# A change to a kernel

A Trainium2 kernel in raw Bass. Each change is traced through the code before it is run; then its result is given, and at the end why.

## The inputs

From the reference program:

~~~python
kernel_name = 'mk_seq_preln_d1_jaxref_r4_e9fa6a'
~~~

The reference program's inputs, by name, type and shape:

~~~text
L0_attn_x: float32 [2, 2048, 256]
L0_attn_Wq: float32 [256, 256]
L0_attn_bq: float32 [256]
L0_attn_Wk: float32 [256, 256]
L0_attn_bk: float32 [256]
L0_attn_Wv: float32 [256, 256]
L0_attn_bv: float32 [256]
L0_attn_Wo: float32 [256, 256]
L0_attn_bo: float32 [256]
L0_ffn_rW1: float32 [256, 512]
L0_ffn_rb1: float32 [512]
L0_ffn_rW2: float32 [512, 4]
L0_ffn_rb2: float32 [4]
L0_ffn_We1: float32 [4, 256, 1024]
L0_ffn_be1: float32 [4, 1024]
L0_ffn_We2: float32 [4, 1024, 256]
L0_ffn_be2: float32 [4, 256]
~~~

## The kernel

This version passes the check below. Parts that the changes do not touch are left out, as marked.

~~~python
from contextlib import ExitStack
import numpy as np
import concourse.bass as bass
from concourse import mybir
F32 = mybir.dt.float32
F32R = mybir.dt.float32r
BF16 = mybir.dt.bfloat16
ALU = mybir.AluOpType
ACT = mybir.ActivationFunctionType
AXIS = mybir.AxisListType
P = 128
BATCH, SEQ, DIM = 2, 2048, 256
HEADS = 16
HD = DIM // HEADS
TOKENS = BATCH * SEQ
TILES = TOKENS // P
BT = 4
BLOCK = BT * P
BLOCKS = TOKENS // BLOCK
BPS = SEQ // BLOCK
ST = SEQ // P
KD = DIM // P
NHEADS = BATCH * HEADS
EXPERTS, HIDDEN, RHID = 4, 1024, 512
MH = HIDDEN // P
MR = RHID // P
JUMP, LOCAL_STRENGTH, WINDOW, EPS = 0.6, 0.4, 3, 1e-10
LN_EPS = 1e-5
PIECES = 2
Q_ROWS, K_ROWS = (0, 1, 0), (0, 0, 1)
STACK = HD * len(Q_ROWS)
SROWS = STACK + PIECES
ROW_TILES = 2
ROW_TILE = P // ROW_TILES
SPLIT = SEQ // ROW_TILES
STACK_ROWS = ROW_TILE + SROWS
STACK_DMAS = 2 * ROW_TILES * len(Q_ROWS)
WIN = P + 2 * WINDOW
BAND = BT * WIN + 2 * WINDOW
LOOK = 20
SHIFT_AT = 13
QUAD = 32
def ds(start, size):
    return bass.ds(start, size)
def twice(engine, pairs, body):
    with engine.Fori(0, pairs - 1) as i:
        body(i, False)
    body(pairs - 1, True)
def wait_apart(engine, count, sem, value, held, held_value):
    if isinstance(value, int):
        engine.wait_ge(sem, value)
    else:
        engine.reg_mov(count, value)
        engine.wait_ge(held, held_value)
        engine.wait_ge(sem, count)
def load_stack(sp, dram, which, rows, stack, n, split, signal):
    for h in range(ROW_TILES):
        toks = slice(h * SPLIT, (h + 1) * SPLIT) if split else slice(0, SEQ)
        for j, c in enumerate(rows):
            row = h * ROW_TILE + j * HD
            sp.dma_start(stack[row:row + HD, :].bitcast(F32),
                         dram["qk_pieces"][which, ds(n, 1), :, c, toks].squeeze(0)).then_inc(signal, 16)
def load_max(sp, dram, q_stack, k_stack, n, signal):
    load_stack(sp, dram, 0, Q_ROWS, q_stack, n, False, signal)
    load_stack(sp, dram, 1, K_ROWS, k_stack, n, True, signal)
def load_score(sp, dram, q_stack, k_stack, n, signal):
    load_stack(sp, dram, 0, Q_ROWS, q_stack, n, True, signal)
    load_stack(sp, dram, 1, K_ROWS, k_stack, n, False, signal)
def project(nc, ctx, dram, keep):
    def sb(name, shape, dt=F32):
        return ctx.enter_context(nc.sbuf_tensor(name, shape, dt))
    def sem(name):
        return ctx.enter_context(nc.semaphore(name))
# ... lines 74 to 84 left out
    psum = ctx.enter_context(nc.psum_tensor("psum_project", [P, 8, BLOCK], F32))
    ps_t = psum[:, 0:2, :]
    ps_qk = [psum[:, 4 + j, :] for j in range(2 * KD)]
    QK = 2 * KD
# ... lines 89 to 96 left out
    def peeled(engine, body):
        body(0, True, False)
        with engine.Fori(1, pairs - 1) as i:
            body(i, False, False)
        body(pairs - 1, False, True)
# ... lines 102 to 104 left out
        def load_x(n, u):
            sp.dma_start(x_sb[:, ds(n * BT, BT), :],
                         dram["x"].rearrange("(n p) f -> p n f", p=P)[:, ds(n * BT, BT), :]).then_inc(x_in[u], 16)
        def load_w(n, signal):
            sp.dma_start(w[n][:], dram[f"w{n}T"].rearrange("(k p) n -> p k n", p=P)).then_inc(signal, 16)
# ... lines 110 to 140 left out
    def _(pool):
        nc.gpsimd.memset(half[:], -0.5).then_inc(pool_set, 1)
        nc.gpsimd.memset(v_sb[:, :, 0, :], 0.0).then_inc(pool_set, 1)
        nc.gpsimd.memset(v_sb[:, :, ST + 1, :], 0.0).then_inc(pool_set, 1)
        pool.wait_ge(pool_set, 3)
        with pool.Fori(0, pairs) as i:
            for u in range(2):
                pool.wait_ge(var_ready, 2 * i + u + 1)
                nc.gpsimd.tensor_tensor(rstd[u][:], var[u][:], half[:], ALU.pow).then_inc(rstd_ready, 1)
    @block.vector
    def _(dve):
        count = dve.alloc_register("project_count")
        def statistics(i, u):
            n = 2 * i + u
            wait_apart(dve, count, x_in[u], 16 * (i + 1), pool_set, 1)
            for t in range(BT):
                last = nc.vector.bn_stats(stats[u][:, t, :], x_sb[:, ds(n * BT + t, 1), :].squeeze(1))
            last.then_inc(stats_done, 1)
            wait_apart(dve, count, stats_done, n + 1, pool_set, 1)
            for t in range(BT):
                last = nc.vector.bn_aggr(mv[u][:, t, :], stats[u][:, t, :])
            last.then_inc(mv_done, 1)
            dve.wait_ge(mv_done, n + 1)
            nc.vector.tensor_scalar_add(var[u][:], mv[u][:, :, 1], LN_EPS).then_inc(var_ready, 1)
        def normalise(i, u):
            n = 2 * i + u
            dve.wait_ge(rstd_ready, n + 1)
            if not (isinstance(n, int) and n < 2):
                dve.wait_ge(t_ready, n - 1)
            for t in range(BT):
                last = nc.vector.tensor_scalar(xn[u][:, t, :], x_sb[:, ds(n * BT + t, 1), :].squeeze(1),
                                               mv[u][:, t, 0:1], rstd[u][:, t:t + 1], ALU.subtract, ALU.mult)
            last.then_inc(xn_ready, 1)
        def split_qk(n, u, meanwhile):
            for j in range(QK):
                if j == 1:
                    meanwhile()
                piece = pieces[u][:, j // KD, j % KD, :, :]
                dve.wait_ge(piece_hi, QK * n + j + 1)
                nc.vector.scalar_tensor_tensor(piece[:, 1, :], ps_qk[j], bias_qk[:, j // KD, j % KD:j % KD + 1],
                                               piece[:, 0, :].bitcast(F32), ALU.add, ALU.subtract
                                               ).then_inc(piece_lo, 1)
# ... lines 183 to 187 left out
        def body(i, first, last):
            for u in range(2):
                if last:
                    split_qk(2 * i + u, u, lambda: None)
                else:
                    statistics(i + 1, u)
                    split_qk(2 * i + u, u, lambda: normalise(i + 1, u))
# ... lines 195 to 197 left out
        def copy_T(n):
            act.wait_ge(t_ready, n + 1)
            nc.scalar.activation(xnT[:, ds(n, 1), :, :].squeeze(1), ps_t, ACT.Copy).then_inc(xnT_ready, 1)
        copy_T(0)
        act.wait_ge(biases_in, 16 * 5)
        def body(i, first, last):
            for u in range(2):
                n = 2 * i + u
                if not first:
                    act.wait_ge(stored[u], 16 * QK * i)
                for j in range(QK):
                    if j == KD and not (last and u):
                        copy_T(n + 1)
                    act.wait_ge(qk_ready, QK * n + j + 1)
                    nc.scalar.activation(pieces[u][:, j // KD, j % KD, 0, :], ps_qk[j], ACT.Identity,
                                         bias=bias_qk[:, j // KD, j % KD:j % KD + 1]).then_inc(piece_hi, 1)
# ... lines 214 to 216 left out
        def transposes(n, u):
            pe.wait_ge(xn_ready, n + 1)
            if not (isinstance(n, int) and n == 0):
                pe.wait_ge(xnT_ready, n)
            for k in range(KD):
                for t in range(BT):
                    last = nc.tensor.transpose(ps_t[:, k, t * P:(t + 1) * P],
                                               xn[u][:, t, k * P:(k + 1) * P], ident[:])
            last.then_inc(t_ready, 1)
# ... lines 226 to 245 left out
def attend(nc, ctx, dram, keep):
    def sb(name, shape, dt=F32):
        return ctx.enter_context(nc.sbuf_tensor(name, shape, dt))
    def sem(name):
        return ctx.enter_context(nc.semaphore(name))
# ... lines 251 to 268 left out
    psum = ctx.enter_context(nc.psum_tensor("psum_attend", [P, 8, BLOCK], F32))
# ... lines 270 to 274 left out
    CH = BPS
    CHUNKS = (0, 2, 1, 3)
    SHIFT_DMAS = PIECES * ROW_TILES
# ... lines 278 to 287 left out
    s_ready, exp_done = sem("s_ready"), sem("exp_done")
# ... lines 289 to 292 left out
    tok_used = sem("tok_used")
    pairs = NHEADS // 2
    PV_OPEN = 2
    SCORE_ONES = 2 * ROW_TILES
    POOL_SET = SCORE_ONES + 2
    VB = 2
    BANKS = VB * BLOCKS
    SHIFT_HALF = 2 * (ST + 1) + 1
    def v_tiles_before(half):
        return half * TILES // (2 * LOOK)
    BANKS_BEFORE_SHIFT = v_tiles_before(SHIFT_HALF) // 2
    def v_tiles(b, vb):
        return v_sb[:, ds((b // BPS) * HEADS, HEADS), ds(1 + (b % BPS) * BT + 2 * vb, 2), :].rearrange(
            "p h t d -> p t h d")
    block = ctx.enter_context(nc.Block())
    @block.sync
    def _(sp):
        def load_shift(m, u):
            sp.wait_ge(shift_copied, m + 1)
            for h in range(ROW_TILES):
                for c in range(PIECES):
                    row, first = h * ROW_TILE + STACK + c, c * ST + h * ST // ROW_TILES
                    sp.dma_start(score_q[u][row:row + 1, :].bitcast(F32).rearrange("o (t q) -> o t q", q=P),
                                 shift_row[first:first + ST // ROW_TILES, :].bitcast(F32)).then_inc(shift_in[u], 16)
        load_max(sp, dram, max_q[1], max_k[1], 1, max_in[1])
        sp.wait_ge(ones_set, SCORE_ONES)
        load_score(sp, dram, score_q[0], score_k[0], 0, score_in[0])
        load_score(sp, dram, score_q[1], score_k[1], 1, score_in[1])
        for dst, src in ((w_o[:], dram["woT"].rearrange("(k p) n -> p k n", p=P)),
                         (w_r1[:], dram["rW1"].rearrange("(k p) n -> p k n", p=P)),
                         (w_r2[:], dram["rW2"].rearrange("(k p) n -> p k n", p=P)),
                         (b_r1[:], dram["rb1"]),
                         (bias_o[:], dram["bo"].rearrange("(o f) -> o f", o=1).partition_broadcast(P))):
            sp.dma_start(dst, src).then_inc(route_in, 16)
        load_shift(0, 0)
        def body(i, last):
            for u in range(2):
                n = 2 * i + u
                if not last:
                    sp.wait_ge(m_ready, 2 * ST * (n + 1))
                    load_max(sp, dram, max_q[u], max_k[u], n + 2, max_in[u])
                if not (last and u):
                    load_shift(n + 1, 1 - u)
                if not last:
                    sp.wait_ge(s_ready, CH * ST * (n + 1))
                    load_score(sp, dram, score_q[u], score_k[u], n + 2, score_in[u])
        twice(sp, pairs, body)
    @block.gpsimd
    def _(pool):
        for u in range(2):
            for h in range(ROW_TILES):
                row = h * ROW_TILE
                nc.gpsimd.memset(score_k[u][row + QUAD:row + SROWS, :].bitcast(F32), 1.0).then_inc(ones_set, 1)
                pool.wait_ge(ones_set, ROW_TILES * u + h + 1)
        for u in range(2):
            nc.gpsimd.memset(v_ones[u][:], 1.0).then_inc(ones_set, 1)
            pool.wait_ge(ones_set, SCORE_ONES + u + 1)
        nc.gpsimd.memset(heads_sb[:], 1.0).then_inc(o_copied, 1)
        pool.wait_ge(o_copied, 1)
        def stage(n, u):
            nc.gpsimd.tensor_copy(v_ones[u][:, :, 0:HD], v_sb[:, ds(n, 1), 1:ST + 1, :].squeeze(1)
                                  ).then_inc(v_in, 1)
        def add_bias(b):
            for vb in range(VB):
                pool.wait_ge(v_copied, VB * b + vb + 1)
                nc.gpsimd.tensor_tensor(v_tiles(b, vb), v_tiles(b, vb),
                                        bias_v[:].rearrange("p (o h d) -> p o h d", o=1, d=HD)
                                        .broadcast_to([P, 2, HEADS, HD]), ALU.add).then_inc(v_biased, 1)
        with pool.Fori(0, BPS) as b:
            add_bias(b)
        pool.wait_ge(v_biased, VB * BPS)
        stage(0, 0)
        pool.wait_ge(v_in, 1)
        stage(1, 1)
        with pool.Fori(BPS, BLOCKS) as b:
            add_bias(b)
        pool.wait_ge(v_biased, VB * BLOCKS)
        pool.wait_ge(route_in, 16 * 5)
        nc.gpsimd.tensor_copy(w_r1_hi[:], w_r1[:]).then_inc(route_split, 1)
        pool.wait_ge(route_split, 1)
        nc.gpsimd.tensor_tensor(w_r1_lo[:], w_r1[:], w_r1_hi[:].bitcast(F32), ALU.subtract).then_inc(route_split, 1)
        pool.wait_ge(route_split, 2)
        nc.gpsimd.tensor_tensor(x_sb[:], x_sb[:], bias_o[:].unsqueeze(1).broadcast_to([P, TILES, DIM]),
                                ALU.add).then_inc(route_split, 1)
        pool.wait_ge(route_split, 3)
        with pool.Fori(0, pairs - 1) as i:
            for u in range(2):
                n = 2 * i + u
                pool.wait_ge(pv_done, ST * (n + 1) + PV_OPEN)
                pool.wait_ge(v_in, n + 2)
                stage(n + 2, u)
    @block.vector
    def _(dve):
        def maxima(g, t):
            for p in range(2):
                dve.wait_ge(m_ready, 2 * g + p + 1)
                nc.vector.tensor_reduce(part_max[:, t, p:p + 1], ps_m[p].rearrange("q b f -> q (b f)"),
                                        axis=AXIS.X, op=ALU.max).then_inc(m_read, 1)
        def split_shift(m):
            dve.wait_ge(m_read, 2 * ST * (m + 1))
            nc.vector.tensor_reduce(neg_max[:], part_max[:], axis=AXIS.X, op=ALU.max, negate=True
                                    ).then_inc(shift_step, 1)
            dve.wait_ge(shift_step, 2 * m + 1)
            if not isinstance(m, int) or m > 0:
                dve.wait_ge(shift_tr, m)
            nc.vector.tensor_copy(shift[:, 0, :], neg_max[:]).then_inc(shift_step, 1)
            dve.wait_ge(shift_step, 2 * m + 2)
            nc.vector.tensor_tensor(shift[:, 1, :], neg_max[:], shift[:, 0, :].bitcast(F32), ALU.subtract
                                    ).then_inc(shift_ready, 1)
        def normalise(n):
            tok = heads_tok[:].rearrange("p (c b e) -> p c b e", c=BT, b=BPS)
            inv = inv_sum[:].rearrange("p (c b) -> p c b", c=BT)
            dve.wait_ge(tok_copied, n + 1)
            nc.vector.reciprocal(inv, tok[:, :, :, HD]).then_inc(inv_ready, 1)
            dve.wait_ge(inv_ready, n + 1)
            out = o_sb[:, ds(n, 1), :, :].squeeze(1).rearrange("p (b c) d -> p c b d", c=BT)
            nc.vector.tensor_tensor(out, tok[:, :, :, 0:HD], inv.unsqueeze(3).broadcast_to([P, BT, BPS, HD]),
                                    ALU.mult).then_inc(tok_used, 1)
        for t in range(ST):
            maxima(t, t)
        split_shift(0)
        for t in range(LOOK - ST):
            maxima(ST + t, t)
        def body(i, last):
            for u in range(2):
                n = 2 * i + u
                for kb in range(ST):
                    ahead = kb + LOOK - ST
                    if not (last and u + ahead // ST > 0):
                        maxima(ST * (n + 1) + ahead, ahead % ST)
                    if kb == 1:
                        normalise(n)
                    if ahead == ST - 1 and not (last and u):
                        split_shift(n + 1)
        twice(dve, pairs, body)
        normalise(NHEADS)
    @block.scalar
    def _(act):
        act.sem_inc(pv_done, PV_OPEN)
        act.sem_inc(tok_used, 1)
        def exp(n, kb, c):
            j, chunk = CH * kb + c, CHUNKS[c]
            if c == 0:
                act.wait_ge(pv_done, ST * n + kb - 1 + PV_OPEN)
            act.wait_ge(s_ready, CH * ST * n + j + 1)
            nc.scalar.activation(probs[kb % 2][:, chunk * BLOCK:(chunk + 1) * BLOCK], ps_s[j % 3], ACT.Exp,
                                 scale=float(HD) ** -0.5).then_inc(exp_done, 1)
        def copy_shift(m):
            act.wait_ge(shift_tr, m + 1)
            nc.scalar.activation(shift_row[:], ps_shift, ACT.Copy).then_inc(shift_copied, 1)
        def copy_tok(n):
            act.wait_ge(tok_used, n + 1)
            act.wait_ge(o_tr, n + 1)
            nc.scalar.activation(heads_tok[:], ps_tr, ACT.Copy).then_inc(tok_copied, 1)
        def copy_v(b, vb):
            act.wait_ge(v_ready, VB * b + vb + 1)
            nc.scalar.activation(v_tiles(b, vb), ps_s[vb].rearrange("p (t h d) -> p t h d", t=2, d=HD), ACT.Copy
                                 ).then_inc(v_copied, 1)
        with act.Fori(0, BANKS_BEFORE_SHIFT // VB) as b:
            for vb in range(VB):
                copy_v(b, vb)
        for r in range(BANKS_BEFORE_SHIFT // VB * VB, BANKS):
            if r == BANKS_BEFORE_SHIFT:
                copy_shift(0)
            copy_v(r // VB, r % VB)
        for c in range(CH):
            exp(0, 0, c)
        def body(i, last):
            for u in range(2):
                n = 2 * i + u
                for kb in range(1, ST):
                    for c in range(CH):
                        if c == CH - 1 and kb == 1:
                            copy_tok(n)
                        if c == CH - 1 and kb == SHIFT_AT + 1 and not (last and u):
                            act.wait_ge(shift_in[u], 16 * SHIFT_DMAS * (i + 1))
                            copy_shift(n + 1)
                        exp(n, kb, c)
                if not (last and u):
                    for c in range(CH):
                        exp(n + 1, 0, c)
                act.wait_ge(o_tr, n + 1)
                act.wait_ge(pv_done, ST * (n + 1) + PV_OPEN)
                nc.scalar.activation(heads_sb[:], ps_o, ACT.Copy).then_inc(o_copied, 1)
        twice(act, pairs, body)
        copy_tok(NHEADS)
    @block.tensor
    def _(pe):
        count = pe.alloc_register("attend_count")
        def maxima(g, t, u, p):
            if not isinstance(g, int) or g > 0:
                pe.wait_ge(m_read, 2 * g + p - 1)
            for h in range(ROW_TILES):
                rows = slice(h * ROW_TILE, h * ROW_TILE + STACK)
                last = nc.tensor.matmul(ps_m[p][:, h, :], max_q[u][rows, t * P:(t + 1) * P],
                                        max_k[u][rows, p * BLOCK:(p + 1) * BLOCK], start=True, stop=True)
            last.then_inc(m_ready, 1)
        def scores(n, kb, u, c):
            j = CH * kb + c
            g = CH * ST * n + j
            used = g if j == 0 else g - 2
            if not isinstance(used, int) or used > 0:
                pe.wait_ge(exp_done, used)
            h, part = CHUNKS[c] // ROW_TILES, CHUNKS[c] % ROW_TILES
            rows = slice(h * ROW_TILE, h * ROW_TILE + SROWS)
            nc.tensor.matmul(ps_s[j % 3], score_k[u][rows, kb * P:(kb + 1) * P],
                             score_q[u][rows, part * BLOCK:(part + 1) * BLOCK], start=True, stop=True
                             ).then_inc(s_ready, 1)
        def values(n, kb, u):
            pe.wait_ge(exp_done, CH * (ST * n + kb + 1))
            if kb == 0:
                pe.wait_ge(o_copied, n + 1)
            for j in range(BPS):
                last = nc.tensor.matmul(ps_o[QUAD * j:QUAD * (j + 1), :], v_ones[u][:, kb, :],
                                        probs[kb % 2][:, j * BLOCK:(j + 1) * BLOCK],
                                        start=kb == 0, stop=kb == ST - 1)
            last.then_inc(pv_done, 1)
        def transpose_shift(m):
            wait_apart(pe, count, shift_ready, m + 1, ones_set, POOL_SET)
            nc.tensor.transpose(ps_shift, shift[:].rearrange("p c t -> p (c t)").bitcast(F32), ident[:]).then_inc(shift_tr, 1)
        def transpose_heads(n):
            pe.wait_ge(o_copied, n + 1)
            for c in range(BT):
                last = nc.tensor.transpose(ps_tr[:, c * P:(c + 1) * P], heads_sb[:, c * P:(c + 1) * P], ident[:])
            last.then_inc(o_tr, 1)
        def project_v(r, t):
            b, vb = r // VB, r % VB
            if t == 0 and r >= VB:
                pe.wait_ge(v_copied, r - VB + 1)
            toks = slice((2 * vb + t) * P, (2 * vb + t + 1) * P)
            for k in range(KD):
                last = nc.tensor.matmul(ps_s[vb][:, t * DIM:(t + 1) * DIM], xnT[:, b, k, toks], w_v[:, k, :],
                                        start=k == 0, stop=k == KD - 1)
            if t == 1:
                last.then_inc(v_ready, 1)
        for t in range(LOOK):
            if t == ST:
                pe.wait_ge(ones_set, POOL_SET)
                pe.wait_ge(max_in[1], 16 * STACK_DMAS)
            for p in range(2):
                half = 2 * t + p
                if half == SHIFT_HALF:
                    pe.wait_ge(m_read, 2 * (ST + 1))
                    transpose_shift(0)
                    pe.wait_ge(shift_copied, 1)
                maxima(t, t % ST, t // ST, p)
                for vt in range(v_tiles_before(half), v_tiles_before(half + 1)):
                    project_v(vt // 2, vt % 2)
        pe.wait_ge(v_copied, BANKS)
        pe.wait_ge(score_in[0], 16 * STACK_DMAS)
        pe.wait_ge(shift_in[0], 16 * SHIFT_DMAS)
        for c in range(CH):
            scores(0, 0, 0, c)
        def body(i, last):
            for u in range(2):
                n = 2 * i + u
                pe.wait_ge(v_in, n + 1)
                for kb in range(ST):
                    ahead = kb + LOOK - ST
                    g, mu = ST * (n + 1) + ahead, (u + 1 + ahead // ST) % 2
                    more_maxima = not (last and u + ahead // ST > 0)
                    more_scores = not (last and u == 1 and kb == ST - 1)
                    nxt = (n, kb + 1, u) if kb < ST - 1 else (n + 1, 0, 1 - u)
                    if ahead == ST and more_maxima:
                        pe.wait_ge(max_in[mu], 16 * STACK_DMAS * (i + 1 + u))
                    if kb == ST - 1 and more_scores:
                        pe.wait_ge(score_in[1 - u], 16 * STACK_DMAS * (i + 1 + u))
                        pe.wait_ge(shift_in[1 - u], 16 * SHIFT_DMAS * (i + 1 + u))
                    if more_scores:
                        scores(*nxt, 0)
                        scores(*nxt, 1)
                    if more_maxima:
                        maxima(g, ahead % ST, mu, 0)
                    if more_scores:
                        scores(*nxt, 2)
                        scores(*nxt, 3)
                    transposes = kb == 0 or (kb == SHIFT_AT and not (last and u))
                    if transposes:
                        pe.wait_ge(m_read, 2 * g if more_maxima else 2 * ST * NHEADS)
                        if kb == 0:
                            transpose_heads(n)
                        else:
                            transpose_shift(n + 1)
                        values(n, kb, u)
                    if more_maxima:
                        if kb == 0:
                            pe.wait_ge(tok_copied, n + 1)
                        if kb == SHIFT_AT:
                            pe.wait_ge(shift_copied, n + 2)
                        maxima(g, ahead % ST, mu, 1)
                    if not transposes:
                        values(n, kb, u)
        twice(pe, pairs, body)
        pe.wait_ge(tok_copied, NHEADS)
        transpose_heads(NHEADS)
def route(nc, ctx, dram, keep):
    def sb(name, shape, dt=F32):
        return ctx.enter_context(nc.sbuf_tensor(name, shape, dt))
    def sem(name):
        return ctx.enter_context(nc.semaphore(name))
    x_sb, v_sb, o_sb, ident, jump = (keep[n] for n in ("x", "v", "o", "ident", "jump"))
    xT_hi, xT_lo, logits = keep["xT_hi"], keep["xT_lo"], keep["logits"]
    w_o, w_r1_hi, w_r1_lo, w_r2, b_r1 = (keep[n] for n in ("w_o", "w_r1_hi", "w_r1_lo", "w_r2", "b_r1"))
    band = sb("band", [P, BAND])
    half = sb("half_route", [P, BT])
    o_st = sb("o_st", [P, BT, DIM])
    v_st = sb("v_st", [P, BT, DIM])
    v_halo = sb("v_halo", [P, DIM])
    attnT = sb("attnT", [P, KD, BLOCK])
    stats = sb("stats_route", [P, BT, 6])
    mv = sb("mv_route", [P, BT, 2])
    var = sb("var_route", [P, BT])
    rstd = sb("rstd_route", [P, BT])
    xn = sb("xn_route", [P, BT, DIM])
    rh = sb("rh", [P, MR, BLOCK])
    logitsT = sb("logitsT", [P, BLOCK])
    psum = ctx.enter_context(nc.psum_tensor("psum_route", [P, 8, BLOCK], F32))
    ps_a = [psum[:, 0, :], psum[:, 1, :]]
    ps_w = psum[:, 2:4, :]
    ps_t = psum[:, 4:6, :]
    ps_r = [psum[:, 6, :], psum[:, 7, :]]
    half_set = sem("half_set")
    band_in, staged = sem("band_in"), sem("staged")
    a_ready = [sem(f"a_ready{m}") for m in range(KD)]
    a_copied = [sem(f"a_copied{m}") for m in range(KD)]
    o_ready, residual = sem("o_ready"), sem("residual")
    stat_step, var_ready, rstd_ready = sem("stat_step"), sem("route_var"), sem("route_rstd")
    xn_ready, t_ready, hi_ready, lo_ready = (sem(n) for n in ("route_xn", "route_t", "hi_ready", "lo_ready"))
    r_ready = [sem(f"r_ready{m}") for m in range(MR)]
    rh_ready = [sem(f"rh_ready{m}") for m in range(MR)]
    lg_ready, lg_copied, lg_tr, lg_read = (sem(n) for n in ("lg_ready", "lg_copied", "lg_tr", "lg_read"))
    block = ctx.enter_context(nc.Block())
    def steps(engine, step, ahead):
        step(0)
        with engine.Fori(1, BLOCKS - ahead) as i:
            step(i)
        for i in range(BLOCKS - ahead, BLOCKS):
            step(i)
    def at_end(i, ahead):
        return isinstance(i, int) and i + ahead >= BLOCKS
    def at_start(i):
        return isinstance(i, int) and i == 0
    @block.sync
    def _(sp):
        sp.dma_start(band[:], dram["band"][0]).then_inc(band_in, 16)
        with sp.Fori(1, BLOCKS) as i:
            sp.wait_ge(a_ready[KD - 1], i)
            sp.dma_start(band[:], dram["band"][ds(i % BPS, 1)].squeeze(0)).then_inc(band_in, 16)
    @block.gpsimd
    def _(pool):
        nc.gpsimd.memset(half[:], -0.5).then_inc(half_set, 1)
        pool.wait_ge(half_set, 1)
        with pool.Fori(0, BLOCKS) as i:
            pool.wait_ge(var_ready, i + 1)
            nc.gpsimd.tensor_tensor(rstd[:], var[:], half[:], ALU.pow).then_inc(rstd_ready, 1)
    @block.scalar
    def _(act):
        def stage(i):
            heads, kt = (i // BPS) * HEADS, (i % BPS) * BT
            if not at_start(i):
                act.wait_ge(a_ready[KD - 1], i)
            def tiles(src, at, n):
                return src[:, ds(heads, HEADS), ds(at, n), :].rearrange("p h t d -> p t h d")
            def to(dst):
                return dst[:].rearrange("p t (h d) -> p t h d", d=HD)
            nc.scalar.activation(to(o_st), tiles(o_sb[:, 1:NHEADS + 1], kt, BT), ACT.Copy)
            nc.scalar.activation(to(v_st), tiles(v_sb, kt + 1, BT), ACT.Copy)
            for p0, p1, at in ((0, 64, kt + BT + 1), (64, 96, kt + BT + 1), (96, P, kt)):
                last = nc.scalar.activation(v_halo[p0:p1, :].rearrange("p (h d) -> p h d", d=HD),
                                            v_sb[p0:p1, ds(heads, HEADS), ds(at, 1), :].squeeze(2), ACT.Copy)
            last.then_inc(staged, 1)
        def copy_heads(i):
            for m in range(KD):
                act.wait_ge(a_ready[m], i + 1)
                if m == 0 and not at_start(i):
                    act.wait_ge(o_ready, i)
                nc.scalar.activation(attnT[:, m, :], ps_a[m], ACT.Copy).then_inc(a_copied[m], 1)
        def copy_hi(i):
            act.wait_ge(t_ready, i + 1)
            nc.scalar.activation(xT_hi[:, :, ds(i * BLOCK, BLOCK)], ps_t, ACT.Copy).then_inc(hi_ready, 1)
        def step(i):
            for m in range(MR):
                act.wait_ge(r_ready[m], i + 1)
                nc.scalar.activation(rh[:, m, :], ps_r[m % 2], ACT.Gelu, bias=b_r1[:, m:m + 1]
                                     ).then_inc(rh_ready[m], 1)
            if not at_end(i, 1):
                copy_hi(i + 1)
            act.wait_ge(lg_ready, i + 1)
            nc.scalar.activation(logitsT[:], ps_r[0], ACT.Copy).then_inc(lg_copied, 1)
            if not at_end(i, 3):
                stage(i + 3)
                copy_heads(i + 3)
        for i in range(3):
            stage(i)
            copy_heads(i)
            if i == 1:
                copy_hi(0)
        steps(act, step, 3)
    @block.vector
    def _(dve):
        count = dve.alloc_register("route_count")
        dve.wait_ge(half_set, 1)
        def read_logits(i):
            dve.wait_ge(lg_tr, i + 1)
            nc.vector.tensor_reduce(logits[:, ds(i * BT, BT), :],
                                    ps_r[1].rearrange("p (c j e) -> p c e j", c=BT, j=MR)[:, :, 0:EXPERTS, :],
                                    axis=AXIS.X, op=ALU.add).then_inc(lg_read, 1)
        def normalise(i):
            tiles = ds(i * BT, BT)
            dve.wait_ge(o_ready, i + 1)
            nc.vector.tensor_tensor(x_sb[:, tiles, :].rearrange("p t f -> p (t f)"),
                                    ps_w.rearrange("p b f -> p (b f)"),
                                    x_sb[:, tiles, :].rearrange("p t f -> p (t f)"), ALU.add).then_inc(residual, 1)
            wait_apart(dve, count, residual, i + 1, half_set, 1)
            for t in range(BT):
                last = nc.vector.bn_stats(stats[:, t, :], x_sb[:, ds(i * BT + t, 1), :].squeeze(1))
            last.then_inc(stat_step, 1)
            wait_apart(dve, count, stat_step, 2 * i + 1, half_set, 1)
            for t in range(BT):
                last = nc.vector.bn_aggr(mv[:, t, :], stats[:, t, :])
            last.then_inc(stat_step, 1)
            dve.wait_ge(stat_step, 2 * i + 2)
            nc.vector.tensor_scalar_add(var[:], mv[:, :, 1], LN_EPS).then_inc(var_ready, 1)
            if not at_start(i) and not (isinstance(i, int) and i == 1):
                read_logits(i - 2)
            dve.wait_ge(rstd_ready, i + 1)
            if not at_start(i):
                dve.wait_ge(t_ready, i)
            for t in range(BT):
                last = nc.vector.tensor_scalar(xn[:, t, :], x_sb[:, ds(i * BT + t, 1), :].squeeze(1),
                                               mv[:, t, 0:1], rstd[:, t:t + 1], ALU.subtract, ALU.mult)
            last.then_inc(xn_ready, 1)
        def step(i):
            cols = ds(i * BLOCK, BLOCK)
            dve.wait_ge(hi_ready, i + 1)
            nc.vector.tensor_tensor(xT_lo[:, :, cols], ps_t, xT_hi[:, :, cols].bitcast(F32), ALU.subtract
                                    ).then_inc(lo_ready, 1)
            if not at_end(i, 1):
                normalise(i + 1)
        normalise(0)
        steps(dve, step, 1)
        for i in range(BLOCKS - 2, BLOCKS):
            read_logits(i)
    @block.tensor
    def _(pe):
        def heads(i):
            pe.wait_ge(band_in, 16 * (i + 1))
            pe.wait_ge(staged, i + 1)
            for m in range(KD):
                if not at_start(i):
                    pe.wait_ge(a_copied[m], i)
                feats = slice(m * P, (m + 1) * P)
                for t in range(BT):
                    nc.tensor.matmul(ps_a[m][:, t * P:(t + 1) * P], o_st[:, t, feats], jump[:],
                                     start=t == 0, stop=False)
                for t in range(BT):
                    q0, q1 = max(0, t * P - WINDOW), min(BLOCK, (t + 1) * P + WINDOW)
                    c0 = t * WIN + q0 - (t * P - WINDOW)
                    nc.tensor.matmul(ps_a[m][:, q0:q1], v_st[:, t, feats], band[:, c0:c0 + q1 - q0],
                                     start=False, stop=False)
                for q0, c0 in ((0, BT * WIN), (BLOCK - WINDOW, BT * WIN + WINDOW)):
                    last = nc.tensor.matmul(ps_a[m][:, q0:q0 + WINDOW], v_halo[:, feats], band[:, c0:c0 + WINDOW],
                                            start=False, stop=q0 > 0)
                last.then_inc(a_ready[m], 1)
        def projection(i):
            for m in range(KD):
                pe.wait_ge(a_copied[m], i + 1)
            if not at_start(i):
                pe.wait_ge(residual, i)
            for t in range(BT):
                for k in range(KD):
                    last = nc.tensor.matmul(ps_w[:, t // 2, (t % 2) * DIM:(t % 2 + 1) * DIM],
                                            attnT[:, k, t * P:(t + 1) * P], w_o[:, k, :],
                                            start=k == 0, stop=k == KD - 1)
            last.then_inc(o_ready, 1)
        def transposes(i):
            pe.wait_ge(xn_ready, i + 1)
            if not at_start(i):
                pe.wait_ge(lo_ready, i)
            for k in range(KD):
                for t in range(BT):
                    last = nc.tensor.transpose(ps_t[:, k, t * P:(t + 1) * P], xn[:, t, k * P:(k + 1) * P], ident[:])
            last.then_inc(t_ready, 1)
        def router(i):
            pe.wait_ge(lo_ready, i + 1)
            cols = ds(i * BLOCK, BLOCK)
            for m in range(MR):
                if m == 0 and not at_start(i):
                    pe.wait_ge(lg_copied, i)
                elif m == 1 and not at_start(i):
                    pe.wait_ge(lg_read, i)
                elif m > 1:
# ... lines 785 to 792 left out
        def router_logits(i):
            for m in range(MR):
                pe.wait_ge(rh_ready[m], i + 1)
            for m in range(MR):
                last = nc.tensor.matmul(ps_r[0][m * QUAD:(m + 1) * QUAD, :], w_r2[:, m, :], rh[:, m, :],
                                        start=True, stop=True)
            last.then_inc(lg_ready, 1)
        def transpose_logits(i):
            pe.wait_ge(lg_copied, i + 1)
            for c in range(BT):
                last = nc.tensor.transpose(ps_r[1][:, c * P:(c + 1) * P], logitsT[:, c * P:(c + 1) * P], ident[:])
            last.then_inc(lg_tr, 1)
        def step(i):
            transposes(i)
            if not at_start(i):
                router_logits(i - 1)
            if not at_end(i, 1):
                projection(i + 1)
            if not at_start(i):
                transpose_logits(i - 1)
            if not at_end(i, 2):
                heads(i + 2)
            router(i)
# ... lines 816 to 821 left out
def experts(nc, ctx, dram, keep):
    def sb(name, shape, dt=F32):
        return ctx.enter_context(nc.sbuf_tensor(name, shape, dt))
    def sem(name):
        return ctx.enter_context(nc.semaphore(name))
    LAG, PS_H, H, HALVES, Y = 2, 4, 2, 4, 2
# ... lines 828 to 835 left out
    before = sb("before", [P, 2, EXPERTS, EXPERTS])
# ... lines 837 to 845 left out
    psum = ctx.enter_context(nc.psum_tensor("psum_experts", [P, 8, BLOCK], F32))
# ... lines 847 to 870 left out
    def _(sp):
        def all_partitions(name, pattern):
            return dram[name].rearrange(pattern, o=1).partition_broadcast(P)
# ... lines 874 to 884 left out
        for e in range(1, EXPERTS):
            if e == 1:
                sp.wait_ge(part_lo, CUT1 + CUT2)
            else:
                sp.wait_ge(lo_set, 2 * (e - 1))
            sp.dma_start(raw1[:], we1[e]).then_inc(raw_in, 16)
# ... lines 891 to 897 left out
    def _(pool):
        for e in range(1, EXPERTS):
            pool.wait_ge(raw_in, 32 * e)
            if e >= 2:
                pool.wait_ge(h_used, MH * BLOCKS * (e - 1) + HALVES)
            for n, (raw, w) in enumerate(((raw1, w1), (raw2, w2))):
                nc.gpsimd.tensor_copy(w[e % 2][0][:], raw[:]).then_inc(hi_set, 1)
                pool.wait_ge(hi_set, 2 * (e - 1) + n + 1)
                nc.gpsimd.tensor_tensor(w[e % 2][1][:], raw[:], w[e % 2][0][:].bitcast(F32), ALU.subtract
                                        ).then_inc(lo_set, 1)
                pool.wait_ge(lo_set, 2 * (e - 1) + n + 1)
# ... lines 909 to 911 left out
        def hi(c):
            raw, w_hi, w_lo = parts[c]
            act.wait_ge(part_in[c], 16)
            nc.scalar.activation(w_hi, raw, ACT.Copy).then_inc(part_hi, 1)
# ... lines 916 to 933 left out
        def gate_op(instruction):
            instruction.then_inc(gate_step, 1)
            done[0] += 1
            dve.wait_ge(gate_step, done[0])
        def lo(c):
            raw, w_hi, w_lo = parts[c]
            dve.wait_ge(part_hi, c + 1)
            nc.vector.tensor_tensor(w_lo, raw, w_hi.bitcast(F32), ALU.subtract).then_inc(part_lo, 1)
# ... lines 942 to 951 left out
        def halves(n, m):
            s = MH * n + m
            dve.wait_ge(h_used, s + 1)
            dve.wait_ge(gelu_done, s + 1 + PS_H)
            nc.vector.tensor_copy(h_hi[m % HALVES][:], h[m % H][:]).then_inc(hi_ready, 1)
            dve.wait_ge(hi_ready, s + 1)
            nc.vector.tensor_tensor(h_lo[m % HALVES][:], h[m % H][:], h_hi[m % HALVES][:].bitcast(F32),
                                    ALU.subtract).then_inc(lo_ready, 1)
# ... lines 960 to 992 left out
            def body(i, last):
                for u in range(2):
                    b = 2 * i + u
                    n = e * BLOCKS + b
                    for m in range(LAG, MH):
                        halves(n, m)
                    if not (last and u and e == EXPERTS - 1):
                        for m in range(LAG):
                            halves(n + 1, m)
                    accumulate(e, b, u)
# ... lines 1003 to 1007 left out
        def hidden(e, b, m):
            s = MH * (e * BLOCKS + b) + m
            pe.wait_ge(gelu_done, s + 1)
            feats, toks = slice(m * P, (m + 1) * P), ds(b * BLOCK, BLOCK)
            hi, lo = w1[e % 2]
            terms = [(w, xs, k) for w, xs in ((hi, xT_hi), (hi, xT_lo), (lo, xT_hi)) for k in range(KD)]
            for j, (w, xs, k) in enumerate(terms):
                last = nc.tensor.matmul(ps_h[m % PS_H], w[:, k, feats], xs[:, k, toks],
                                        start=j == 0, stop=j == len(terms) - 1)
            last.then_inc(h_ready, 1)
# ... lines 1018 to 1053 left out
def program(nc, dram):
    with ExitStack() as whole:
        def sb(name, shape, dt=F32):
            return whole.enter_context(nc.sbuf_tensor(name, shape, dt))
# ... lines 1058 to 1061 left out
        dram["qk_pieces"] = nc.dram_tensor("qk_pieces", (2, NHEADS, HD, PIECES, SEQ), F32, kind="Internal").ap()
        with ExitStack() as tokens:
            keep["v"] = tokens.enter_context(nc.sbuf_tensor("v_sb", [P, NHEADS, ST + 2, HD], F32))
            keep["o"] = tokens.enter_context(nc.sbuf_tensor("o_sb", [P, NHEADS + 1, ST, HD], F32))
            keep["w_o"] = tokens.enter_context(nc.sbuf_tensor("w_o", [P, KD, DIM], F32))
            for n in ("w_r1_hi", "w_r1_lo"):
                keep[n] = tokens.enter_context(nc.sbuf_tensor(n, [P, KD, RHID], F32R))
            keep["w_r2"] = tokens.enter_context(nc.sbuf_tensor("w_r2", [P, MR, QUAD], F32))
            keep["b_r1"] = tokens.enter_context(nc.sbuf_tensor("b_r1", [P, MR], F32))
            with ExitStack() as heads:
                for n, toks in (("max_q0", SEQ), ("max_k0", SPLIT)):
                    keep[n] = heads.enter_context(nc.sbuf_tensor(n, [STACK_ROWS, toks], F32R))
                keep["w_v"] = heads.enter_context(nc.sbuf_tensor("w_v", [P, KD, DIM], F32))
                keep["bias_v"] = heads.enter_context(nc.sbuf_tensor("bias_v", [P, DIM], F32))
# ... lines 1076 to 1079 left out
            for n in ("xT_hi", "xT_lo"):
                keep[n] = whole.enter_context(nc.sbuf_tensor(n, [P, KD, TOKENS], F32R, side="right"))
# ... lines 1082 to 1104 left out
def kernel(**inputs):
# ... lines 1106 to 1113 left out
    def columns(v):
        return v.reshape(-1, P).T
# ... lines 1116 to 1126 left out
    dram = {n: nc.dram_tensor(f"in_{n}", v.shape, mybir.dt.from_np(v.dtype), kind="ExternalInput").ap()
            for n, v in arrays.items()}
    dram["out"] = nc.dram_tensor("out", (TOKENS, DIM), F32, kind="ExternalOutput").ap()
# ... lines 1130 to 1133 left out
~~~

## The check

Each version is built for the chip and then run in the instruction-level simulator with its race detector on. The run must end, and the outputs must be finite and agree with the reference within bounds. A version can fail by a data race, a semaphore race, a deadlock, NaN or inf, wrong values, a read of memory that it has not written, or a refusal by the build. The simulator fills memory that was never written with NaN and refuses most reads of bytes that still belong to an earlier tile.

## Change 1, to the kernel above

~~~diff
--- before.py
+++ after.py
@@ -490,7 +490,7 @@
         def scores(n, kb, u, c):
             j = CH * kb + c
             g = CH * ST * n + j
-            used = g if j == 0 else g - 2
+            used = g - 2
             if not isinstance(used, int) or used > 0:
                 pe.wait_ge(exp_done, used)
             h, part = CHUNKS[c] // ROW_TILES, CHUNKS[c] % ROW_TILES
@@ -565,7 +565,6 @@
                         maxima(g, ahead % ST, mu, 0)
                     if more_scores:
                         scores(*nxt, 2)
-                        scores(*nxt, 3)
                     transposes = kb == 0 or (kb == SHIFT_AT and not (last and u))
                     if transposes:
                         pe.wait_ge(m_read, 2 * g if more_maxima else 2 * ST * NHEADS)
@@ -573,15 +572,15 @@
                             transpose_heads(n)
                         else:
                             transpose_shift(n + 1)
-                        values(n, kb, u)
+                    values(n, kb, u)
+                    if more_scores:
+                        scores(*nxt, 3)
                     if more_maxima:
                         if kb == 0:
                             pe.wait_ge(tok_copied, n + 1)
                         if kb == SHIFT_AT:
                             pe.wait_ge(shift_copied, n + 2)
                         maxima(g, ahead % ST, mu, 1)
-                    if not transposes:
-                        values(n, kb, u)
         twice(pe, pairs, body)
         pe.wait_ge(tok_copied, NHEADS)
         transpose_heads(NHEADS)
~~~

### Trace

1. Hunks in order.
 - In `scores`, `used = g if j == 0 else g - 2` becomes `used = g - 2`. This touches the `exp_done` wait before a write to `ps_s[j % 3]`.
 - In the PE `body`, `scores(*nxt, 3)` leaves its place after `scores(*nxt, 2)`.
 - `values(n, kb, u)` becomes unconditional after the optional transposes, then `scores(*nxt, 3)`, then `maxima(..., 1)`. The trailing `if not transposes: values` goes. This touches `ps_s`, `ps_o`, `probs`, `s_ready`, `pv_done` and the order of `m_ready`. No wait disappears; only the count in `scores` changes.

2. Slots of `ps_s` inside one head. `j = CH * kb + c` runs 0..63, and the bank is `ps_s[j % 3]`. For j = 7, slot 1 was last used by j = 4, so exps up to j = 4 must be done: `exp_done` at 64n + 5. The wait gives g - 2 = 64n + 5, which is exact. The same holds for every j from 3 to 63.

3. Head boundary. Does g - 2 still cover reuse when j restarts at 0? A head has 64 scores, and 64 % 3 = 1. The last three scores, j = 61, 62, 63, lie in slots 1, 2, 0. The next head's j = 0 lies in slot 0, the bank just written by j = 63.
 - j = 0, n = 1: g = 64. The old wait was `exp_done` >= 64, so exp 63 was finished. The new one is >= 62, so only exps 0..61 are finished. Exp 63, the reader of slot 0, is not covered.
 - j = 1: slot 1, last user j = 61, needs 62; the wait is 63. Enough.
 - j = 2: slot 2, last user j = 62, needs 63; the wait is 64. Enough.
 Only j = 0 loses its protection.

4. Could some other wait order exp 63 before that matmul? PE order for n = 0:
 - kb = 14: scores(0,15,·) c = 0, 1, maxima p0, c = 2, then `values(0,14)` waiting `exp_done` >= 60, then c = 3 (g = 63, wait 61), then maxima p1 waiting on `m_read`.
 - kb = 15: `score_in[1]`, `shift_in[1]`, then `scores(1, 0, 1, 0)` waiting 62. `values(0,15)`, which waits 64, comes later.
 `score_in[1]` for head 1 comes from a load made before the loop. `shift_in[1]` follows `copy_shift(1)`, which ACT issues at kb = SHIFT_AT + 1 = 14, before exp(0,14,3). `m_read` is a DVE count of maxima and does not depend on any exp of kb = 15. None of them implies exp 63.

5. ACT's side: `exp(0, 15, 3)` waits `s_ready` >= 64, met by score 63, and reads `ps_s[0]`. Nothing makes score 64 wait for that read. With `exp_done` = 62, exp 62 is only starting, so exp 63 stands behind it in ACT's queue while PE may already write slot 0 with head 1's scores. The Trainium skill states that TensorE writing and ScalarE reading one PSUM bank and quadrant together is a collision, and that engines are ordered only by semaphores. The read is therefore unordered with the overwrite. The definition of `ps_s` is in left-out lines, but `ps_s[j % 3]` with literal index 0 is the same bank whatever its address.

6. Does the move of `scores(*nxt, 3)` make a cycle? At kb = 0, c = 3 waits `exp_done` >= 64n + 5, i.e. exp(n,1,0). That exp waits `pv_done` >= 16n + 0 + 2, where 2 is the initial `PV_OPEN`: values only up to the previous head. ACT then does exp c = 1, 2 and `copy_tok(n)`, which needs `o_tr`, given by `transpose_heads(n)` already issued. `values(n,0)` needs exps of kb = 0, whose c = 3 score was issued the trip before. It closes.

7. kb = SHIFT_AT = 13: c = 0, 1, 2 of kb 14, then `transpose_shift`, `values(n,13)`, then c = 3 waiting for exp(n,14,0), which needs values up to 12. `copy_shift(n + 1)` stands before exp(n,14,3) and needs only `shift_tr`, already issued. No cycle.

8. kb = 15: `values(n,15)` waits 64n + 64, all exps of the head, whose scores are all issued. Then score(n+1,0,3) waits for exp(n+1,0,0), which needs values up to (n,14). No cycle. In the last trip `more_scores` is false at kb = 15, and score c = 3 is skipped with it. The prologue `scores(0,0,0,0)` has used = -2, an int, so no wait, as with 0 before; `v_copied` >= `BANKS` covers the banks.

9. `probs[kb % 2]`: exp(n,kb,0) still waits for values of kb - 2, whose order on PE is unchanged. `load_score` still waits for all 64 scores of the head.

10. Weighing: no deadlock, and no new order among the increments of any one semaphore. One fault remains: PE's score j = 0 of each head from 1 on overwrites slot 0 without waiting for exp 63 of the head before. It is met first at head 0's kb = 15, and the race detector should report it as an unordered PE write against an ACT read; wrong probabilities would only be the later consequence. The forecast is a data race.

Verdict before the run: it fails with a data race (chance of passing: 3 in 100).

### Result

The version failed with a data race.

~~~text
PsumBankConflict: PSUM bank conflict (core 0): PE WRITE(psum_attend) and the earlier Activation READ(psum_attend) both use PSUM bank 0, partitions 0-31, and nothing orders them: the earlier instruction is Activation instruction #123 and engine PE is only synchronized with Activation instructions through #121.
Prior Instruction I-2258 : ACT Activation wait:S[s_ready]>=R[Activation_tmp_2255] out=[dt.float32@probs1_set+1536:[[2048, 128], [1, 512]]] in=[dt.float32@psum_attend_set:[[4096, 128], [1, 512]], 0, 0.25, 0] func=ActivationFunctionType.Exp  update:S[exp_done]++1
Current Instruction I-3718 :  PE Matmult wait:S[exp_done]>=R[PE_tmp_3715] out=[dt.float32@psum_attend_set:[[4096, 128], [1, 512]]] in=[dt.float32r@score_q1_set:[[1024, 50], [1, 512]], dt.float32r@score_k1_set:[[2048, 50], [1, 128]]] start_tensor_calc=True stop_tensor_calc=True tile_size=(64, 128) tile_position=(0, 0)  update:S[s_ready]++1
~~~

## Trying a fix

Steps 3 to 5 found it. The `Activation` read I-2258 fits `exp(0, 15, 3)` (`probs1_set+1536`, bank 0), and `Matmult` I-3718 is `scores(1, 0, 1, 0)`; its count 62 stops at #121, two short of #123. Only the `used` line needs `g` back at `j == 0`.

~~~diff
--- before.py
+++ after.py
@@ -491,5 +491,5 @@
             j = CH * kb + c
             g = CH * ST * n + j
-            used = g - 2
+            used = g if j == 0 else g - 2
             if not isinstance(used, int) or used > 0:
                 pe.wait_ge(exp_done, used)
~~~

At `j == 0` PE now waits for 64 exps per finished head, so the last read of slot 0 precedes the write. The risk is a cycle at kb = 15: exp(n,15,3) needs score (n,15,3), issued in the trip before, and values only through (n,13), also issued. So the stronger wait closes, and the moved `values` and `scores(*nxt, 3)` stay. A second fault hidden in that order looks unlikely. Chance of passing: 93 in 100.

The patched version passed the check.

The pass confirms that the wait on all the exps of the finished head closes the fault without a deadlock; the patched version was not run on a chip. The patch adds no more order than slot 0 needs. It gives up the uniform count of the change, and with it the overlap of a head's first score with the last exps before it. The two moved calls were tested only together.

## Why change 1 failed

The deciding rule is that TensorE and ScalarE may not use one PSUM bank and quadrant at once, so a semaphore has to order them; it comes from the Trainium skill. Before the change, `used = g if j == 0 else g - 2` supplied that order at the start of each head from 1 on. A chip would be harmed (not run): exp 63 could read overwritten scores or collide.

The trace in hindsight. Step 7 is false in a detail: it says that `copy_shift(n + 1)` needs only `shift_tr`, but ACT first waits on `shift_in[u]` there. PE has already waited for that same count before head n's first score, so the conclusion of no cycle stands.

Steps 3 and 4 decided the case, and they hold. Recounted, the waits at j = 0, 1, 2 of head 1 are 62, 63, 64 against needs of 64, 62, 63. Step 5 did not need the left-out definition of `ps_s`.

Steps 6 to 8 cleared the moved `scores(*nxt, 3)` and the unconditional `values(n, kb, u)` of deadlock. The patched version keeps both moves and ended its run, so the simulator bears that out.

To carry over. When the slot index of a rotating buffer restarts each round while its reuse wait counts on over all rounds, check whether the trip count (here 64) is a multiple of the slot count (here 3). If it is not, recount which earlier reader the first slots of the next round must wait for.
